# A change to a kernel

A Trainium2 kernel in raw Bass. Each change is traced through the code before it is run; then its result is given, and at the end why.

## The inputs

From the reference program:

~~~python
kernel_name = 'mk_gnn_preln_d1_gnn_r32_4738a3'
~~~

The reference program's inputs, by name, type and shape:

~~~text
x: float32 [3125, 128]
src: int32 [103125]
dst: int32 [103125]
L0_gnn_W_in: float32 [128, 256]
L0_gnn_b_in: float32 [256]
L0_gnn_router_W: float32 [3, 512, 8]
L0_gnn_router_b: float32 [3, 8]
L0_gnn_weak_W: float32 [3, 4, 256, 256]
L0_gnn_weak_b: float32 [3, 4, 256]
L0_gnn_strong_W1: float32 [3, 4, 256, 512]
L0_gnn_strong_b1: float32 [3, 4, 512]
L0_gnn_strong_W2: float32 [3, 4, 512, 256]
L0_gnn_strong_b2: float32 [3, 4, 256]
L0_gnn_conf_W: float32 [3, 256, 1]
L0_gnn_conf_b: float32 [3, 1]
L0_gnn_W_out: float32 [256, 128]
L0_gnn_b_out: float32 [128]
~~~

## The kernel

This version passes the check below. Parts that the changes do not touch are left out, as marked.

~~~python
import concourse.bass as bass
from concourse import mybir
from contextlib import ExitStack
F32 = mybir.dt.float32
F32R = mybir.dt.float32r
BF16 = mybir.dt.bfloat16
F16 = mybir.dt.float16
I32 = mybir.dt.int32
U32 = mybir.dt.uint32
ACT = mybir.ActivationFunctionType
ALU = mybir.AluOpType
AX = mybir.AxisListType
P = 128
EPS = 1e-5
def gnn_program(nc, x, edges, dst, w_in, b_in, route_w, route_b, pieces, weak_b, b1, b2, w_out, b_out, out):
    N, IN = x.shape
    E = edges.shape[0]
    LAYERS, _, KR, NE1 = route_w.shape
    NE = NE1 - 1
    NWEAK = weak_b.shape[1]
    NSTRONG = NE - NWEAK
    WQ = pieces.shape[1]
    KH = KR // 2
    H = KH * P
    KF = b1.shape[2] // NSTRONG
    OUT = w_out.shape[2]
    NB = (N + P - 1) // P
    LROWS = N - (NB - 1) * P
    WIN = 16
    CH = 5
    PCH = 2
    CAP = CH * P
    GROUPS = (N + WIN - 1) // WIN
    GP = P // WIN
    GBODY = 2 * GP
    SLOTS = GBODY * CH
    MW = NB * WIN
# ... lines 38 to 49 stand in the diff
    starts_dram = nc.dram_tensor("starts_scratch", (2 * P,), I32)
    at_upper_dram = nc.dram_tensor("at_upper_scratch", (NB, P, NB * P), BF16)
    slot_x = nc.dram_tensor("slot_inputs", (XROWS, H), F32)
    slot_y = nc.dram_tensor("slot_results", (YROWS, H), F32)
    with ExitStack() as ctx:
        def sb(name, shape, dt, c=ctx):
            return c.enter_context(nc.sbuf_tensor(name, list(shape), dt))
        def sem(name):
            return ctx.enter_context(nc.semaphore(name))
        h_hi = sb("h_hi", [P, NB, H], F32R)
        h_lo = sb("h_lo", [P, NB, H], F32R)
        h_logits = sb("h_logits", [P, NB, NE1], F32)
        rdeg = sb("rdeg", [P, NB], F32)
        route_sb = sb("route_sb", [P, LAYERS, KR, NE1], F32)
        route_b_sb = sb("route_b_sb", [1, LAYERS, NE1], F32)
# ... lines 65 to 69 left out
        region_0 = sb("region_0", [P, NE], F32)
# ... lines 71 to 73 left out
        bank = [ctx.enter_context(nc.psum_tensor(f"bank{i}", [P, 512], F32)) for i in range(8)]
        held = sem("held")
        def hold(eng, s, value):
            eng.wait_ge(s, value)
            eng.sem_inc(held, 1)
# ... lines 79 to 84 left out
        def parts_of_block(dve, b, u):
# ... lines 86 to 88 left out
            nc.vector.tensor_tensor(lo, h_new[:, u], hi, ALU.subtract).then_inc(parts_done, 1)
        def keep_block(act, n, b, u, logits=True):
# ... lines 91 to 94 left out
            if logits:
                hold(act, hl_done, n + 3)
                nc.scalar.activation(h_logits[:, bass.ds(b, 1)].rearrange("p o e -> p (o e)"),
                                     bank[4 + u][:, 0:NE1], ACT.Copy).then_inc(hl_kept, 1)
# ... lines 99 to 114 left out
        with ExitStack() as c1:
# ... lines 116 to 143 left out
            ed = sb1("ed", [P, 2, SLOTS, 2], I32)
# ... lines 145 to 148 left out
            col = sb1("col", [P, SLOTS], F32)
# ... lines 150 to 168 left out
            y_ready = sem("y_ready")
# ... lines 170 to 179 left out
            ed_in = [sem("ed_in0"), sem("ed_in1")]
            keys_ready = sem("keys_ready")
# ... lines 182 to 188 left out
            piece_free = sem("piece_free")
# ... lines 190 to 194 left out
            BODIES = TRIPS
            @block.sync
            def _(sp):
                sp.dma_start(x_all[:, 0:NB - 1], x[0:(NB - 1) * P, :].rearrange("(b p) f -> p b f", p=P)).then_inc(x_in, 16)
                sp.wait_ge(s_zero, 1)
                sp.dma_start(x_all[0:LROWS, NB - 1], x[(NB - 1) * P:N, :]).then_inc(x_in, 16)
# ... lines 201 to 204 left out
                sp.dma_start(b_in_sb[:], b_in.rearrange("(o f) -> o f", o=1).to_broadcast([P, H])).then_inc(s_wait, 16)
# ... lines 206 to 214 left out
                def fetch(b, par, count):
                    hold(sp, keys_ready, b + 1)
                    with sp.Fori(0, count) as g:
                        first = sp.value_load(start_row[0:1, bass.ds(b * GBODY + g, 1)], min_val=0, max_val=E - CAP)
                        sp.dma_start(ed[:, par, bass.ds(g * CH, CH), :],
                                     edges[bass.ds(first, CAP), :].rearrange("(p k) two -> p k two", k=CH)
                                     ).then_inc(ed_in[par], 16)
                def store(k, slot, uses):
                    hold(sp, rdeg_ready, k + 3)
                    sp.dma_start(at_dram[bass.ds(k, 1)].rearrange("o p c -> p (o c)"),
                                 piece[:, slot].rearrange("p s d -> p (s d)")).then_inc(at_stored[slot], 16)
# ... lines 226 to 239 stand in the diff
                    if par == 0:
                        sp.wait_ge(ed_in[0], 16 * GBODY * (BODIES // 2))
                        fetch(BODIES, 0, LASTG)
                store(NB - 1, 0, BODIES + 1)
            @block.gpsimd
            def _(pool):
# ... lines 246 to 265 left out
                nc.gpsimd.affine_select(out=identf[:], in_=identf[:], compare_op=ALU.not_equal, fill=1.0,
                                        base=0, pattern=[[-1, P]], channel_multiplier=1)
                nc.gpsimd.affine_select(out=before_b[:], in_=before_b[:], compare_op=ALU.is_gt, fill=0.0,
                                        base=0, pattern=[[1, P]], channel_multiplier=-1)
                pool.drain().then_inc(s_const, 1)
                pool.wait_ge(idx_ready, 1)
                for k in range(2):
                    nc.gpsimd.indirect_dma_start(
                        out=rows_i[:, k, :], out_offset=None, in_=dst.rearrange("(p k) -> p k", p=ROWS),
                        in_offset=bass.IndirectOffsetOnAxis(ap=row_idx[:, k:k + 1], axis=0),
                        bounds_check=ROWS - 1, oob_is_err=False).then_inc(rows_in[k], 16)
# ... lines 277 to 292 left out
            def _(act):
                act.sem_inc(win_evac, 4)
                act.sem_inc(hT_ready, 2)
                act.sem_inc(hl_kept, 2)
                act.sem_inc(h0_ready, 2)
                act.wait_ge(s_const, 1)
                act.wait_ge(var_ready, 1)
                nc.scalar.activation(std[:], mv[:, :, 1], ACT.Sqrt, bias=epsc[:, 0:1]).then_inc(std_ready, 1)
                def relu(b):
                    act.wait_ge(yT_done, b + 1)
                    act.wait_ge(proj_done, b + 1)
                    nc.scalar.activation(h0[:, b % 2], bank[b % 2][:, 0:P], ACT.Relu).then_inc(h0_ready, 1)
# ... lines 305 to 309 left out
                def evacuate(n, gi, slot):
                    act.wait_ge(win_done, n + 5)
                    nc.scalar.activation(piece[:, slot, :, (gi % GP) * WIN:(gi % GP + 1) * WIN],
                                         bank[gi % 4][:, 0:MW].rearrange("p (s d) -> p s d", d=WIN),
                                         ACT.Copy).then_inc(win_evac, 1)
# ... lines 315 to 327 stand in the diff
                act.wait_ge(s_cleared, 4 * BODIES * 16)
            @block.vector
            def _(dve):
                dve.sem_inc(keys_ready, 2)
                dve.sem_inc(rdeg_ready, 2)
# ... lines 333 to 347 left out
                nc.vector.tensor_scalar(row_idx[:], full_rows[:], float(ROWS - 1), None, ALU.min).then_inc(idx_ready, 1)
# ... lines 349 to 351 left out
                for b in range(NB):
                    nc.vector.tensor_scalar(x_all[:, b, :], x_all[:, b, :], mv[:, b, 0:1], rstd[:, b:b + 1],
                                            ALU.subtract, ALU.mult).then_inc(y_ready, 1)
# ... lines 355 to 363 left out
                nc.vector.tensor_scalar(start_i[:], start_f[:], float(E - CAP), None, ALU.min).then_inc(start_ready, 1)
# ... lines 365 to 372 left out
                def keys(b, par, n):
# ... lines 374 to 386 left out
                    dve.drain().then_inc(keys_ready, 1)
# ... lines 388 to 402 left out
                def reciprocal_degree(k, slot):
# ... lines 404 to 406 left out
                    nc.vector.reciprocal(rdeg[:, bass.ds(k, 1)], rdeg[:, bass.ds(k, 1)]).then_inc(rdeg_ready, 1)
                with dve.Fori(0, BODIES // 2) as i:
                    for par in range(2):
                        dve.wait_ge(ed_in[par], 16 * GBODY * (i + 1))
# ... lines 411 to 416 left out
                dve.wait_ge(ed_in[0], 16 * (GBODY * (BODIES // 2) + LASTG))
# ... lines 418 to 426 left out
            def _(pe):
                pe.sem_inc(win_done, 4)
                pe.sem_inc(proj_done, 2)
                pe.sem_inc(hT_done, 2)
                pe.sem_inc(hl_done, 2)
                pe.sem_inc(deg_done, 2)
# ... lines 433 to 438 left out
                def transpose_x(b):
                    pe.wait_ge(y_ready, b + 1)
# ... lines 441 to 486 left out
        with ExitStack() as cg:
# ... lines 488 to 522 left out
            def _(sp):
# ... lines 524 to 526 left out
                with sp.Else():
                    sp.dma_start(g_ed[:], edges.rearrange("(p k) two -> p k two", p=ROWS)).then_inc(g_in, 16)
                    sp.sem_inc(g_free, 1)
                    with sp.Fori(0, NB) as b:
# ... lines 531 to 536 left out
                        sp.sem_inc(g_free, 1)
# ... lines 538 to 551 left out
            def _(dve):
# ... lines 553 to 555 left out
                with dve.Else():
                    dve.sem_inc(g_taken, 1)
                    dve.wait_ge(g_const, 1)
                    dve.wait_ge(g_in, 16)
                    src, to = g_ed[:, :, 0], g_ed[:, :, 1]
# ... lines 561 to 601 left out
            def _(pe):
# ... lines 603 to 605 left out
                with pe.Else():
                    pe.sem_inc(g_mult, 1)
# ... lines 608 to 614 left out
                    with pe.Fori(0, NB) as b:
                        hold(pe, g_taken, b + 1)
                        edge_of_block(True)
                        with pe.Fori(0, NCH) as c:
# ... lines 619 to 621 left out
                                nc.tensor.matmul(bank[j][:, 0:w], g_hot_s[:], g_hot_m[:, 512 * j:512 * j + w],
                                                 start=False, stop=False, skip_group_check=True)
                            nc.tensor.matmul(bank[BANKS][:, 0:1], g_hot_d[:], onesb[0:ROWS, 0:1], start=False, stop=False,
# ... lines 625 to 635 stand in the diff
        GFIRST, GOTHER = (NB - 1) // GOT + 1, (NB - 1) // GOT
        FIRST, SECOND = TRIPS + 1, TRIPS
        SC = 5
        assert NB % SC == 0
        def join(eng, n):
            eng.drain().then_inc(phase_end, 1)
# ... lines 642 to 653 stand in the diff
                for v in range(GOT):
                    collect(pool, y_got, l, GOT * i + v, v)
            collect(pool, y_got, l, NB - 1, 0, LROWS)
        def combine(dve, y_got, l, b, v, i, rows=P):
            n = NB * (l + 1) + b
            R = slice(0, rows)
            hold(dve, got[v], 32 * ((GOTHER if v else GFIRST) * l + i + 1))
            hold(dve, hT_done, n + 1)
            for k, part in enumerate((h_hi, h_lo)):
                nc.vector.scalar_tensor_tensor(y_got[R, v, k], y_got[R, v, k], g_all[R, bass.ds(b, 1), k],
                                               part[R, bass.ds(b, 1)].rearrange("p o f -> p (o f)"), ALU.mult, ALU.add)
            dve.drain()
            nc.vector.tensor_tensor(h_new[R, v % 2], y_got[R, v, 0], y_got[R, v, 1], ALU.add).then_inc(new_ready, 1)
        def in_pairs(eng, step):
            with eng.Fori(0, TRIPS) as i:
                for u in range(2):
                    step(2 * i + u, u, i)
            step(NB - 1, 0, TRIPS)
        with ExitStack() as c2:
            def sb2(name, shape, dt):
                return sb(name, shape, dt, c2)
# ... lines 675 to 687 stand in the diff
            stage = stage_f[:].rearrange("p (u f) -> p u f", u=2)
            x_rows = stage_f[:, 0:2 * H].rearrange("p (s f) -> p s f", s=2)
            v = stage_f[:, 2 * H:2 * H + 2 * TOK].rearrange("p (u n) -> p u n", u=2)
            w_hi = sb2("w_hi", [P, WQ, 512], F32R)
            w_lo = sb2("w_lo", [P, WQ, 512], F32R)
            bias = sb2("bias", [P, NE, H], F32)
            b1_sb = sb2("b1_sb", [P, NSTRONG * KF], F32)
            lg = sb2("lg", [P, NE1], F32)
            top = sb2("top", [P, 8], F32)
            idx = sb2("idx", [P, 8], U32)
# ... lines 698 to 709 left out
            slot_now = sb2("slot_now", [P, 2, 2], U32)
# ... lines 711 to 713 left out
            shift = sb2("shift", [P, NE], F32)
            taken = sb2("taken", [P, NE], F32)
            taken_i = sb2("taken_i", [P, NE], I32)
# ... lines 717 to 720 left out
            plan = sb2("plan", [1, 4 * NE], I32)
            zeroed = sem("zeroed")
# ... lines 723 to 731 left out
            agg_ready = sem("agg_ready")
            agg_free = sem("agg_free")
# ... lines 734 to 746 left out
            xl_ready = sem("xl_ready")
            unit_done = sem("unit_done")
            hi_ready = sem("hi_ready")
# ... lines 750 to 774 stand in the diff
                    join(eng, 3 * l + 1)
                    phase_b(l, False)
                    join(eng, 3 * l + 2)
                    phase_c(l)
                    join(eng, 3 * l + 3)
                phase_a(LAYERS - 1)
                join(eng, 3 * LAYERS - 2)
                phase_b(LAYERS - 1, True)
            assert TRIPS - 1 == 1 + WQ // 2
            def blocks_of_a(eng, step):
                step(0, 0, 0, None, 0)
                step(0, 1, 1, None, 1)
                with eng.Fori(1, TRIPS - 1) as i:
                    step(i, 2 * i, 0, 2 * i - 2, None)
                    step(i, 2 * i + 1, 1, 2 * i - 1, None)
                step(TRIPS - 1, NB - 3, 0, None, None)
                step(TRIPS - 1, NB - 2, 1, None, None)
                step(TRIPS, NB - 1, 0, None, NB - 1)
            def uses(l, b_turn, u):
                return (SECOND if u else FIRST) * l + b_turn
            @block.sync
            def _(sp):
# ... lines 797 to 813 left out
                def phase_a(l):
# ... lines 815 to 818 left out
                    def fast(i, b, u, q, end):
                        if end not in (0, 1):
                            load(b, u, uses(l, i, u))
# ... lines 822 to 833 left out
                def phase_b(l, last):
                    def rows(X, first):
                        hold(sp, xT_done, X + 1)
                        sp.dma_start(x_rows[:], slot_x[bass.ds(first, TOK), :].rearrange("(s p) f -> p s f", p=P)
# ... lines 838 to 875 stand in the diff
                act.sem_inc(aT_ready, 2)
# ... lines 877 to 887 stand in the diff
                        nc.scalar.activation(w_hi[:, bass.ds(q, 1)].rearrange("p o f -> p (o f)"), stage[:, u],
                                             ACT.Copy).then_inc(w_hi_done, 1)
                    def convert(m, u, use, upper=False):
                        hold(act, at_in[u], 16 * (use + 1))
                        hold(act, pass_done, m + 1)
                        at = at_in_sb[:, u].rearrange("p s d -> p (s d)")
                        if upper:
                            at = at.bitcast(BF16)
                        for c in range(NB // SC):
                            cols = slice(c * SC * P, (c + 1) * SC * P)
                            last = nc.scalar.activation(at_r[:, u].rearrange("p s d -> p (s d)")[:, cols], at[:, cols],
                                                        ACT.Copy)
                            last.then_inc(at_ready, 1)
                        act.drain().then_inc(at_used[u], 1)
                    def transposed(b, u):
                        hold(act, aT_done, NB * l + b + 1)
                        nc.scalar.activation(aT[:, u].rearrange("p k n -> p (k n)"), bank[2 + u][:, 0:H], ACT.Copy
# ... lines 905 to 908 left out
                    def fast(i, b, u, q, end):
# ... lines 910 to 913 left out
                        if end != NB - 1:
                            convert(NB * l + b + 1, 1 - u, uses(l, i + u, 1 - u))
                        if end != 0:
                            exponentials(b - 1)
                    def general(i, b, u, q, end):
                        n = NB * l + b
                        convert(2 * n, 0, n)
                        convert(2 * n + 1, 1, n, upper=True)
# ... lines 922 to 926 left out
                    with act.If(slow == 0):
                        convert(NB * l, 0, uses(l, 0, 0))
                        blocks_of_a(act, fast)
                    with act.Else():
                        blocks_of_a(act, general)
                    act.nop()
# ... lines 933 to 963 stand in the diff
            @block.vector
            def _(dve):
                dve.sem_inc(combined, GOT)
                dve.sem_inc(w_split, 2)
                dve.sem_inc(agg_ready, 2)
                dve.sem_inc(lg_taken, 1)
                dve.sem_inc(lo_ready, 2)
                dve.sem_inc(y_ready, 2)
                dve.wait_ge(zeroed, 1)
                def phase_a(l):
                    nc.vector.tensor_copy(next_slot[:], region_0[:])
                    dve.drain()
                    def weights(u, q):
                        hold(dve, w_hi_done, WQ * l + q + 1)
                        at = bass.ds(q, 1)
                        nc.vector.tensor_tensor(w_lo[:, at].rearrange("p o f -> p (o f)"), stage[:, u],
                                                w_hi[:, at].rearrange("p o f -> p (o f)"), ALU.subtract).then_inc(w_split, 1)
                    def mean(b, u):
# ... lines 982 to 988 stand in the diff
                        dve.wait_ge(lg_done, n + 1)
                        nc.vector.tensor_tensor(lg[:], bank[4][:, 0:NE1],
                                                h_logits[:, bass.ds(b, 1)].rearrange("p o e -> p (o e)"), ALU.add
# ... lines 992 to 994 left out
                        nc.vector.tensor_scalar(dz[:, 1:2], lg[:, NE:NE1], -1.0, None, ALU.mult)
                        dve.drain()
                        nc.vector.max_index(idx[:], top[:], lg[:, 0:NE])
                        nc.vector.tensor_tensor(dz[:, 0:1], top[:, 1:2], top[:, 0:1], ALU.subtract)
# ... lines 999 to 1007 left out
                        R = slice(0, LROWS if last else P)
                        nc.vector.tensor_tensor(member[R], hots[R, 0], hots[R, 1], ALU.add).then_inc(member_ready, 1)
                    def place(b, u):
                        n = NB * l + b
                        hold(dve, ex_ready, n + 1)
                        nc.vector.tensor_scalar(den[:], ex[:], 1.0, None, ALU.add)
# ... lines 1014 to 1016 left out
                        nc.vector.tensor_tensor(gt[:, 0:1], rec[:, 0:1], rec[:, 1:2], ALU.mult)
                        hold(dve, rank_done, n + 1)
                        nc.vector.tensor_tensor(pos[:], bank[5][:, 0:NE], next_slot[:], ALU.add)
                        dve.drain()
                        nc.vector.tensor_tensor(gt[:, 1:2], gt[:, 0:1], ex[:, 0:1], ALU.mult)
                        nc.vector.tensor_tensor(prod[:], hots[:], pos[:].unsqueeze(1).to_broadcast([P, 2, NE]), ALU.mult)
                        nc.vector.tensor_tensor(next_slot[:], bank[5][:, NE:2 * NE], next_slot[:], ALU.add)
                        dve.drain()
# ... lines 1025 to 1030 stand in the diff
                    def step(i, b, u, q, end):
                        mean(b, u)
                        if q is not None:
                            weights(u, q)
                        if end != 0:
                            place(b - 1, 1 - u)
                        choose(b, end == NB - 1)
                    blocks_of_a(dve, step)
# ... lines 1039 to 1047 stand in the diff
                    nc.vector.tensor_copy(sums[0][:, NE:2 * NE], plan_f[:, 0:NE])
                    dve.drain()
                    for k, step_ in enumerate((1, 2, 4)):
                        a, b = sums[k % 2], sums[(k + 1) % 2]
                        nc.vector.tensor_tensor(b[:, NE:2 * NE], a[:, NE:2 * NE], a[:, NE - step_:2 * NE - step_], ALU.add)
                        dve.drain()
                    s = sums[1]
                    nc.vector.tensor_scalar(plan_f[:, NE:2 * NE], s[:, NE - 1:2 * NE - 1], tiles_before[:, 0:1], None, ALU.add)
# ... lines 1056 to 1062 stand in the diff
                    nc.vector.tensor_tensor(tiles_before[:], tiles_before[:], s[:, 2 * NE - 1:2 * NE], ALU.add)
                    dve.drain()
                    nc.vector.tensor_copy(plan[:], plan_f[0:1, :])
# ... lines 1066 to 1068 left out
                    nc.vector.tensor_tensor(moved[:], moved[:], shift[:].unsqueeze(1).to_broadcast([P, 2 * NB, NE]), ALU.mult)
                    dve.drain()
                    nc.vector.tensor_reduce(idx_all[:], moved[:], AX.X, ALU.add)
# ... lines 1072 to 1101 stand in the diff
                        combine(dve, y_got, l, b, v, i, rows)
                        dve.drain().then_inc(combined, 1)
                        parts_of_block(dve, b, v % 2)
                    with dve.Fori(0, (NB - 1) // GOT) as i:
                        for v in range(GOT):
                            step(GOT * i + v, v, i)
                    step(NB - 1, 0, (NB - 1) // GOT, LROWS)
                layers(phase_a, phase_b, phase_c, dve)
            @block.tensor
            def _(pe):
                slow = pe.value_load(slow_flag[0:1, 0:1], min_val=0, max_val=1)
                pe.sem_inc(pass_done, 2)
                pe.sem_inc(xT_done, 1)
                def phase_a(l):
# ... lines 1116 to 1137 left out
                    def aggregate(i, b, u, end, both):
# ... lines 1139 to 1156 left out
                        pe.sem_inc(agg_done, 1)
# ... lines 1158 to 1161 left out
                    pe.nop()
                    ranks(NB - 2)
                    transpose_mean(NB - 1, 0)
# ... lines 1165 to 1186 stand in the diff
                                last.then_inc(y_done, 1)
                            return
# ... lines 1189 to 1201 stand in the diff
                                if s == 0:
                                    hold(pe, lo_ready, KF * S + f + 3)
                                q = NWEAK + KH * NSTRONG + (e - NWEAK) * (KF // 2) + f // 2
                                cols = slice((f % 2) * H, (f % 2 + 1) * H)
                                for j, (a, w) in enumerate(((act_hi, w_hi), (act_lo, w_hi), (act_hi, w_lo))):
                                    last = nc.tensor.matmul(bank[3 + s][:, 0:H], a[:, f, s * P:(s + 1) * P],
# ... lines 1208 to 1214 stand in the diff
                        n = NB * (l + 1) + b
                        transpose_block(pe, n, u)
                        logits_of_block(pe, n, u, l + 1)
                    in_pairs(pe, step)
                layers(phase_a, phase_b, phase_c, pe)
        with ExitStack() as c3:
            L = LAYERS - 1
            x_all = sb("x_out", [P, NB, OUT], F32, c3)
            y_got = sb("y_got", [P, GOT, 2, H], F32, c3)
            w_out_sb = sb("w_out_sb", [P, KH, OUT], F32, c3)
# ... lines 1225 to 1233 left out
            def _(sp):
                sp.dma_start(x_all[:, 0:NB - 1], x[0:(NB - 1) * P, :].rearrange("(b p) f -> p b f", p=P)).then_inc(o_in, 16)
                sp.dma_start(x_all[0:LROWS, NB - 1], x[(NB - 1) * P:N, :]).then_inc(o_in, 16)
# ... lines 1237 to 1243 left out
                sp.dma_start(out[(NB - 1) * P:N, :], x_all[0:LROWS, NB - 1]).then_inc(o_stored, 16)
# ... lines 1245 to 1258 left out
            def _(dve):
                dve.sem_inc(o_ready, 2)
# ... lines 1261 to 1265 left out
                def finish(b, u, rows=P):
                    hold(dve, o_done, b + 1)
                    at = x_all[0:rows, bass.ds(b, 1)].rearrange("p o f -> p (o f)")
                    nc.vector.tensor_tensor(at, at, bank[4 + u][0:rows, 0:OUT], ALU.add).then_inc(o_ready, 1)
# ... lines 1270 to 1296 left out
def kernel(**inputs):
# ... lines 1298 to 1301 left out
    L, NS, H, F = a["strong_W1"].shape
    NW = a["weak_W"].shape[1]
    NE = NW + NS
# ... lines 1305 to 1308 left out
    first = a["strong_W1"].reshape(L, NS * 2, P, F)
# ... lines 1310 to 1332 left out
~~~

## The check

Each version is built for the chip and then run in the instruction-level simulator with its race detector on. The run must end, and the outputs must be finite and agree with the reference within bounds. A version can fail by a data race, a semaphore race, a deadlock, NaN or inf, wrong values, a read of memory that it has not written, or a refusal by the build. The simulator fills memory that was never written with NaN and refuses most reads of bytes that still belong to an earlier tile.

## Change 1, to the kernel above

~~~diff
--- before.py
+++ after.py
@@ -38,12 +38,13 @@
     ROWS = 125
     ROWLEN = E // ROWS
     TOK = 2 * P
-    REGION = -(-N // TOK) * TOK
+    PAIR = 2 * TOK
+    REGION = -(-N // PAIR) * PAIR
     TRIPS = (NB - 1) // 2
     XR = -(-(NE * REGION + TOK) // (2 * TRIPS * P))
     XROWS = XR * 2 * TRIPS * P
-    LTILES = 2 * N // TOK + NE
-    YR = -(-(LTILES + 1) * TOK // (2 * TRIPS * P))
+    LPAIRS = (2 * N + NE * (PAIR - 1)) // PAIR
+    YR = -(-(LPAIRS * PAIR + TOK) // (2 * TRIPS * P))
     YROWS = YR * 2 * TRIPS * P
     assert ROWS * ROWLEN == E and NB % 2 == 1 and KH == 2 and WQ <= 2 * TRIPS and WQ % 2 == 0
     at_dram = nc.dram_tensor("at_scratch", (NB, P, NB * P), F16)
@@ -226,14 +227,14 @@
                     hold(sp, at_stored[slot], 16 * uses)
                     sp.sem_inc(piece_free, 1)
                 sp.sem_inc(piece_free, 2)
-                fetch(0, 0, GBODY)
-                fetch(1, 1, GBODY)
+                fetch(0, 0, GBODY // 2)
+                fetch(1, 1, GBODY // 2)
                 with sp.Fori(0, BODIES // 2 - 1) as i:
                     for par in range(2):
                         store(4 * i + 2 * par, 0, 2 * i + par + 1)
                         store(4 * i + 2 * par + 1, 1, 2 * i + par + 1)
                         hold(sp, ed_in[par], 16 * GBODY * (i + 1))
-                        fetch(2 * i + 2 + par, par, GBODY)
+                        fetch(2 * i + 2 + par, par, GBODY // 2)
                 for par in range(2):
                     store(NB - 5 + 2 * par, 0, BODIES - 1 + par)
                     store(NB - 4 + 2 * par, 1, BODIES - 1 + par)
@@ -315,13 +316,31 @@
                 def clear(slots, per, k):
                     act.dma_start(slots[bass.ds(k * per * P, per * P), :].rearrange("(p r) f -> p r f", p=P),
                                   zero[:].unsqueeze(1).to_broadcast([P, per, H])).then_inc(s_cleared, 16)
-                with act.Fori(0, BODIES) as i:
+                def fetch(b, par, g):
+                    first = act.value_load(start_row[0:1, bass.ds(b * GBODY + g, 1)], min_val=0, max_val=E - CAP)
+                    act.dma_start(ed[:, par, g * CH:(g + 1) * CH, :],
+                                  edges[bass.ds(first, CAP), :].rearrange("(p k) two -> p k two", k=CH)
+                                  ).then_inc(ed_in[par], 16)
+                act.wait_ge(start_in, 16)
+                for par in range(2):
+                    for g in range(GBODY // 2, GBODY):
+                        fetch(par, par, g)
+                def turn(b, par, more):
+                    if more:
+                        hold(act, keys_ready, b + 3)
                     for k in range(2):
-                        clear(slot_x, XR, 2 * i + k)
-                        clear(slot_y, YR, 2 * i + k)
-                        act.wait_ge(piece_free, 2 * i + k + 1)
+                        clear(slot_x, XR, 2 * b + k)
+                        clear(slot_y, YR, 2 * b + k)
+                        act.wait_ge(piece_free, 2 * b + k + 1)
                         for gi in range(GP):
-                            evacuate((2 * i + k) * GP + gi, gi, k)
+                            if more and gi % 2:
+                                fetch(b + 2, par, GBODY // 2 + (k * GP + gi) // 2)
+                            evacuate((2 * b + k) * GP + gi, gi, k)
+                with act.Fori(0, BODIES // 2 - 1) as i:
+                    for par in range(2):
+                        turn(2 * i + par, par, True)
+                for par in range(2):
+                    turn(BODIES - 2 + par, par, False)
                 act.wait_ge(piece_free, NB)
                 for gi in range(LASTG):
                     evacuate(2 * BODIES * GP + gi, gi, 0)
@@ -625,11 +644,12 @@
                                              skip_group_check=True).then_inc(g_mult, 1)
                         edge_of_block(False).then_inc(g_sum, 1)
                 pe.nop()
+        slot_here = sem("slot_here")
         combined = sem("combined")
         phase_end = sem("phase_end")
         g_all = sb("g_all", [P, NB, 2], F32)
         slots_all = sb("slots_all", [P, 2 * NB], U32)
-        slot_get = sb("slot_get", [P, 2, 2], U32)
+        slot_get = sb("slot_get", [P, 4, 2], U32)
         GOT = 4
         assert (NB - 1) % GOT == 0
         got = [sem(f"got{i}") for i in range(GOT)]
@@ -642,12 +662,12 @@
             hold(eng, phase_end, 5 * n)
         def collect(pool, y_got, l, b, v, rows=P):
             hold(pool, combined, NB * l + b + 1)
-            nc.gpsimd.tensor_copy(slot_get[:, v % 2], slots_all[:, bass.ds(2 * b, 2)])
-            pool.drain()
+            nc.gpsimd.tensor_copy(slot_get[:, v], slots_all[:, bass.ds(2 * b, 2)]).then_inc(slot_here, 1)
+            hold(pool, slot_here, NB * l + b + 1)
             for k in range(2):
                 nc.gpsimd.indirect_dma_start(
                     out=y_got[0:rows, v, k], out_offset=None, in_=slot_y[:],
-                    in_offset=bass.IndirectOffsetOnAxis(ap=slot_get[0:rows, v % 2, k:k + 1], axis=0),
+                    in_offset=bass.IndirectOffsetOnAxis(ap=slot_get[0:rows, v, k:k + 1], axis=0),
                     bounds_check=YROWS - 1, oob_is_err=False).then_inc(got[v], 16)
         def collect_all(pool, y_got, l):
             with pool.Fori(0, (NB - 1) // GOT) as i:
@@ -675,13 +695,15 @@
             at_in_sb = sb2("at_in_sb", [P, 2, NB, P], F16)
             shared = sb2("shared", [P, 2 * NB * P], F32R)
             at_r = shared[:].rearrange("p (u s d) -> p u s d", u=2, d=P)
-            x_hi = shared[:, 0:KH * TOK].rearrange("p (k n) -> p k n", k=KH)
-            x_lo = shared[:, KH * TOK:2 * KH * TOK].rearrange("p (k n) -> p k n", k=KH)
-            act_hi = shared[:, 2 * KH * TOK:2 * KH * TOK + KF * TOK].rearrange("p (k n) -> p k n", k=KF)
-            act_lo = shared[:, (2 * KH + KF) * TOK:(2 * KH + KF) * TOK + KF * TOK].rearrange("p (k n) -> p k n", k=KF)
+            parts = shared[:, 0:4 * KH * TOK].rearrange("p (u h k n) -> p u h k n", u=2, h=2, k=KH)
+            x_hi, x_lo = parts[:, :, 0], parts[:, :, 1]
+            acts = shared[:, 4 * KH * TOK:4 * KH * TOK + 2 * KF * TOK].rearrange("p (h k n) -> p h k n", h=2, k=KF)
+            act_hi, act_lo = acts[:, 0], acts[:, 1]
             pool_f = sb2("phase_buffer", [P, 8 * H], F32)
             agg = pool_f[:, 0:2 * H].rearrange("p (u f) -> p u f", u=2)
             aT = pool_f[:, 2 * H:4 * H].rearrange("p (u k n) -> p u k n", u=2, k=KH)
+            AGG = 4
+            agg_out = pool_f[:, 4 * H:8 * H].rearrange("p (u f) -> p u f", u=AGG)
             y_sb = pool_f[:, 4 * H:8 * H].rearrange("p (u s f) -> p u s f", u=2, s=2)
             y_got = pool_f[:].rearrange("p (u k f) -> p u k f", u=GOT, k=2)
             stage_f = sb2("stage", [P, 2 * 512], F32)
@@ -750,25 +772,27 @@
             lo_ready = sem("lo_ready")
             y_done = sem("y_done")
             y_ready = sem("y_ready2")
-            y_out = sem("y_out")
+            y_out = [sem("y_out0"), sem("y_out1")]
+            x_bank = (0, 7)
             unit_bank = (1, 2, 5, 6)
             block = c2.enter_context(nc.Block())
             def each_expert(eng, tile, last=None):
-                def planned(k, e):
-                    return eng.value_load(plan[0:1, k * NE + e:k * NE + e + 1], min_val=0, max_val=LAYERS * LTILES)
+                def planned(k, e, most):
+                    return eng.value_load(plan[0:1, k * NE + e:k * NE + e + 1], min_val=0, max_val=most)
                 for e in range(NE):
-                    count = eng.value_load(plan[0:1, e:e + 1], min_val=1, max_val=REGION // TOK)
-                    base = planned(1, e)
-                    sbase = planned(2, e) if e >= NWEAK else 0
-                    lbase = eng.value_load(plan[0:1, 3 * NE + e:3 * NE + e + 1], min_val=0, max_val=LTILES - 1)
+                    count = eng.value_load(plan[0:1, e:e + 1], min_val=1, max_val=REGION // PAIR)
+                    base = planned(1, e, LAYERS * LPAIRS)
+                    sbase = planned(2, e, LAYERS * LPAIRS) if e >= NWEAK else 0
+                    lbase = planned(3, e, LPAIRS - 1)
                     with eng.Fori(0, count) as t:
-                        Y = nc.s_assert_within(lbase + t, 0, LTILES - 1, skip_runtime_bounds_check_because=
-                                               "the layer's tiles are at most LTILES")
-                        tile(e, t, base + t, sbase + t, Y)
+                        Y = nc.s_assert_within(lbase + t, 0, LPAIRS - 1, skip_runtime_bounds_check_because=
+                                               "the layer's pairs are at most LPAIRS")
+                        for p in range(2):
+                            tile(e, t, p, 2 * (base + t) + p, 2 * (sbase + t) + p, base + t, Y)
                 if last is not None:
                     last(base + count)
             def first_tile(eng):
-                return eng.value_load(plan[0:1, NE:NE + 1], min_val=0, max_val=LAYERS * LTILES)
+                return 2 * eng.value_load(plan[0:1, NE:NE + 1], min_val=0, max_val=LAYERS * LPAIRS)
             def layers(phase_a, phase_b, phase_c, eng):
                 with eng.Fori(0, LAYERS - 1) as l:
                     phase_a(l)
@@ -838,38 +862,52 @@
                                      ).then_inc(x_in2, 16)
                     if not last:
                         load_first(l + 1)
-                    each_expert(sp, lambda e, t, G, S, Y: rows(G + l, t * TOK + REGION * e),
-                                lambda G: rows(G + l, XROWS - TOK))
+                    each_expert(sp, lambda e, t, p, G, S, pair, Y: rows(G + l, t * PAIR + (REGION * e + p * TOK)),
+                                lambda pairs: rows(2 * pairs + l, XROWS - TOK))
                 load_first(0)
                 layers(phase_a, phase_b, lambda l: None, sp)
             @block.gpsimd
             def _(pool):
-                pool.sem_inc(agg_free, 2)
+                pool.sem_inc(agg_free, AGG)
                 nc.gpsimd.memset(pool_f[:], 0.0)
                 for t in (sums[0], sums[1], tiles_before, strong_shift, plan_f):
                     nc.gpsimd.memset(t[:], 0.0)
-                pool.drain().then_inc(zeroed, 1)
+                pool.drain()
+                for p in range(2):
+                    nc.gpsimd.dma_start(slot_y[YROWS - (2 - p) * P:YROWS - (1 - p) * P, :], y_sb[:, p, 0]
+                                        ).then_inc(y_out[p], 16)
+                    pool.wait_ge(y_out[p], 16)
+                pool.sem_inc(zeroed, 1)
                 def phase_a(l):
                     nc.gpsimd.dma_start(bias[:, 0:NWEAK, :], weak_b[bass.ds(l, 1)].to_broadcast([P, NWEAK, H])
                                         ).then_inc(small_in, 16)
                     nc.gpsimd.dma_start(bias[:, NWEAK:NE, :], b2[bass.ds(l, 1)].to_broadcast([P, NSTRONG, H])
                                         ).then_inc(small_in, 16)
                     nc.gpsimd.dma_start(b1_sb[:], b1[bass.ds(l, 1)].rearrange("o p u -> p (o u)")).then_inc(small_in, 16)
-                    def scatter(b, u, uses, rows=P):
+                    def scatter(b, v, rows=P):
                         n = NB * l + b
                         hold(pool, slot_ready, n + 1)
                         for k in range(2):
                             nc.gpsimd.indirect_dma_start(
-                                out=slot_x[:], out_offset=bass.IndirectOffsetOnAxis(ap=slot_now[0:rows, u, k:k + 1], axis=0),
-                                in_=agg[0:rows, u], in_offset=None, bounds_check=XROWS - 1, oob_is_err=False
+                                out=slot_x[:], out_offset=bass.IndirectOffsetOnAxis(ap=slot_now[0:rows, v % 2, k:k + 1], axis=0),
+                                in_=agg_out[0:rows, v], in_offset=None, bounds_check=XROWS - 1, oob_is_err=False
                                 ).then_inc(scattered, 16)
                         hold(pool, scattered, 32 * (n + 1))
                         pool.sem_inc(agg_free, 1)
-                    with pool.Fori(0, TRIPS) as i:
-                        for u in range(2):
-                            scatter(2 * i + u, u, i)
-                    scatter(NB - 1, 0, TRIPS, LROWS)
-                layers(phase_a, lambda l, last: None, lambda l: collect_all(pool, y_got, l), pool)
+                    with pool.Fori(0, (NB - 1) // AGG) as i:
+                        for v in range(AGG):
+                            scatter(AGG * i + v, v)
+                    scatter(NB - 1, 0, LROWS)
+                def phase_b(l, last):
+                    def store(e, t, p, G, S, pair, Y):
+                        hold(pool, y_ready, 2 * G + 4)
+                        nc.gpsimd.dma_start(slot_y[bass.ds(Y * PAIR + p * TOK, TOK), :].rearrange("(s p) f -> p s f", p=P),
+                                            y_sb[:, p]).then_inc(y_out[p], 16)
+                    def stored(pairs):
+                        for p in range(2):
+                            hold(pool, y_out[p], 16 * (pairs + 1))
+                    each_expert(pool, store, stored)
+                layers(phase_a, phase_b, lambda l: collect_all(pool, y_got, l), pool)
             @block.scalar
             def _(act):
                 slow = act.value_load(slow_flag[0:1, 0:1], min_val=0, max_val=1)
@@ -877,11 +915,6 @@
                 act.sem_inc(hi_ready, KF)
                 for u in range(2):
                     act.sem_inc(at_used[u], 1)
-                act.wait_ge(zeroed, 1)
-                for u in range(2):
-                    act.dma_start(slot_y[YROWS - TOK:YROWS, :].rearrange("(s p) f -> p s f", p=P), y_sb[:, u]
-                                  ).then_inc(y_out, 16)
-                    act.wait_ge(y_out, 16 * (u + 1))
                 def phase_a(l):
                     def weights(i, u, q):
                         hold(act, w_in_[u], 16 * (WQ // 2 * l + i))
@@ -933,31 +966,26 @@
                     transposed(NB - 1, 0)
                     exponentials(NB - 1)
                 def phase_b(l, last):
-                    def upper(X):
+                    def upper(X, p):
                         act.wait_ge(xT_done, X + 2)
-                        nc.scalar.activation(x_hi[:].rearrange("p k n -> p (k n)"), bank[0][:], ACT.Copy
+                        nc.scalar.activation(x_hi[:, p].rearrange("p k n -> p (k n)"), bank[x_bank[p]][:], ACT.Copy
                                              ).then_inc(xh_ready, 1)
-                    def tile(e, t, G, S, Y):
-                        X = G + l
+                    def tile(e, t, p, G, S, pair, Y):
                         if e < NWEAK:
-                            hold(act, y_done, 2 * G + 2)
-                        else:
-                            for f in range(KF):
-                                hold(act, unit_done, KF * S + f + 1)
-                                act.wait_ge(lo_ready, KF * S + f + 1)
-                                src = bank[unit_bank[f]][:, 0:TOK]
-                                col = (e - NWEAK) * KF + f
-                                nc.scalar.activation(v[:, f % 2], src, ACT.Relu, bias=b1_sb[:, col:col + 1])
-                                nc.scalar.activation(act_hi[:, f], src, ACT.Relu, bias=b1_sb[:, col:col + 1])
-                                act.drain().then_inc(hi_ready, 1)
-                        upper(X + 1)
-                        hold(act, y_ready, 2 * G + 4)
-                        hold(act, y_out, 16 * (G + 2))
-                        act.dma_start(slot_y[bass.ds(Y * TOK, TOK), :].rearrange("(s p) f -> p s f", p=P),
-                                      y_sb[:, bass.ds(G % 2, 1)].rearrange("p o s f -> p (o s) f")).then_inc(y_out, 16)
+                            upper(G + l + 1, 1 - p)
+                            return
+                        for f in range(KF):
+                            hold(act, unit_done, KF * S + f + 1)
+                            act.wait_ge(lo_ready, KF * S + f + 1)
+                            src = bank[unit_bank[f]][:, 0:TOK]
+                            col = (e - NWEAK) * KF + f
+                            nc.scalar.activation(v[:, f % 2], src, ACT.Relu, bias=b1_sb[:, col:col + 1])
+                            nc.scalar.activation(act_hi[:, f], src, ACT.Relu, bias=b1_sb[:, col:col + 1]
+                                                 ).then_inc(hi_ready, 1)
+                        upper(G + l + 1, 1 - p)
                     hold(act, small_in, 48 * (l + 1))
-                    upper(first_tile(act) + l)
-                    each_expert(act, tile, lambda G: hold(act, y_out, 16 * (G + 2)))
+                    upper(first_tile(act) + l, 0)
+                    each_expert(act, tile)
                 def phase_c(l):
                     in_pairs(act, lambda b, u, uses: keep_block(act, NB * (l + 1) + b, b, u))
                 layers(phase_a, phase_b, phase_c, act)
@@ -982,7 +1010,9 @@
                         n = NB * l + b
                         hold(dve, agg_done, n + 1)
                         hold(dve, agg_free, n + 1)
-                        nc.vector.tensor_scalar(agg[:, u], bank[u][:, 0:H], rdeg[:, bass.ds(b, 1)], None, ALU.mult
+                        nc.vector.tensor_scalar(agg[:, u], bank[u][:, 0:H], rdeg[:, bass.ds(b, 1)], None, ALU.mult)
+                        nc.vector.tensor_scalar(agg_out[:, bass.ds(b % AGG, 1)].rearrange("p o f -> p (o f)"),
+                                                bank[u][:, 0:H], rdeg[:, bass.ds(b, 1)], None, ALU.mult
                                                 ).then_inc(agg_ready, 1)
                     def choose(b, last=False):
                         n = NB * l + b
@@ -1025,6 +1055,7 @@
                         nc.vector.tensor_reduce(slot_f[:], prod[:], AX.X, ALU.add)
                         nc.vector.tensor_copy(g_all[:, bass.ds(b, 1)].rearrange("p o k -> p (o k)"), gt[:])
                         dve.drain()
+                        hold(dve, agg_free, n + AGG - 1)
                         nc.vector.tensor_copy(slot_now[:, u], slot_f[:])
                         nc.vector.tensor_copy(slots_f[:, bass.ds(2 * b, 2)], slot_f[:])
                         dve.drain().then_inc(slot_ready, 1)
@@ -1039,9 +1070,9 @@
                     place(NB - 1, 0)
                     nc.vector.tensor_tensor(taken[:], next_slot[:], region_0[:], ALU.subtract)
                     dve.drain()
-                    nc.vector.tensor_scalar(taken_i[:], taken[:], float(TOK - 1), None, ALU.add)
-                    dve.drain()
-                    nc.vector.tensor_scalar(taken_i[:], taken_i[:], TOK.bit_length() - 1, None, ALU.logical_shift_right)
+                    nc.vector.tensor_scalar(taken_i[:], taken[:], float(PAIR - 1), None, ALU.add)
+                    dve.drain()
+                    nc.vector.tensor_scalar(taken_i[:], taken_i[:], PAIR.bit_length() - 1, None, ALU.logical_shift_right)
                     dve.drain()
                     nc.vector.tensor_scalar(plan_f[:, 0:NE], taken_i[:], 1.0, None, ALU.max)
                     dve.drain()
@@ -1056,7 +1087,7 @@
                     nc.vector.tensor_tensor(strong_shift[:], strong_shift[:], s[:, NE + NWEAK - 1:NE + NWEAK], ALU.add)
                     dve.drain()
                     nc.vector.tensor_copy(plan_f[:, 3 * NE:4 * NE], s[:, NE - 1:2 * NE - 1])
-                    nc.vector.scalar_tensor_tensor(shift[:], s[:, NE - 1:2 * NE - 1], float(TOK), region_0[:],
+                    nc.vector.scalar_tensor_tensor(shift[:], s[:, NE - 1:2 * NE - 1], float(PAIR), region_0[:],
                                                    ALU.mult, ALU.subtract)
                     nc.vector.tensor_scalar(plan_f[:, 2 * NE + NWEAK:3 * NE], plan_f[:, NE + NWEAK:2 * NE],
                                             strong_shift[:, 0:1], None, ALU.subtract)
@@ -1072,30 +1103,30 @@
                     dve.drain()
                     nc.vector.tensor_tensor(slots_all[:], slots_f[:], idx_all[:], ALU.add)
                 def phase_b(l, last):
-                    def lower(X):
+                    def lower(X, p):
                         hold(dve, xh_ready, X + 1)
-                        nc.vector.tensor_tensor(x_lo[:].rearrange("p k n -> p (k n)"), bank[0][:],
-                                                x_hi[:].rearrange("p k n -> p (k n)"), ALU.subtract).then_inc(xl_ready, 1)
-                    def results(e, G):
-                        hold(dve, y_out, 16 * (G + 1))
+                        nc.vector.tensor_tensor(x_lo[:, p].rearrange("p k n -> p (k n)"), bank[x_bank[p]][:],
+                                                x_hi[:, p].rearrange("p k n -> p (k n)"), ALU.subtract
+                                                ).then_inc(xl_ready, 1)
+                    def results(e, G, p, pair):
+                        hold(dve, y_out[p], 16 * (pair + 1))
                         for s in range(2):
-                            y = y_sb[:, bass.ds(G % 2, 1), s].rearrange("p o f -> p (o f)")
                             hold(dve, y_done, 2 * G + s + 1)
-                            i = nc.vector.tensor_tensor(y, bank[3 + s][:, 0:H], bias[:, e], ALU.add)
+                            i = nc.vector.tensor_tensor(y_sb[:, p, s], bank[3 + s][:, 0:H], bias[:, e], ALU.add)
                             if e < NWEAK:
                                 dve.drain()
-                                i = nc.vector.tensor_scalar(y, y, 0.0, None, ALU.max)
+                                i = nc.vector.tensor_scalar(y_sb[:, p, s], y_sb[:, p, s], 0.0, None, ALU.max)
                             i.then_inc(y_ready, 1)
-                    def tile(e, t, G, S, Y):
+                    def tile(e, t, p, G, S, pair, Y):
                         if e >= NWEAK:
                             for f in range(KF):
                                 hold(dve, hi_ready, KF * S + f + KF + 1)
                                 nc.vector.tensor_tensor(act_lo[:, f], v[:, f % 2], act_hi[:, f], ALU.subtract
                                                         ).then_inc(lo_ready, 1)
-                        lower(G + l + 1)
-                        results(e, G)
+                        lower(G + l + 1, 1 - p)
+                        results(e, G, p, pair)
                     hold(dve, small_in, 48 * (l + 1))
-                    lower(first_tile(dve) + l)
+                    lower(first_tile(dve) + l, 0)
                     each_expert(dve, tile)
                 def phase_c(l):
                     def step(b, v, i, rows=P):
@@ -1165,22 +1196,22 @@
                     logits(NB - 1, 0)
                     ranks(NB - 1)
                 def phase_b(l, last):
-                    def transposes(X):
+                    def transposes(X, p):
                         hold(pe, x_in2, 16 * (X + 1))
                         for k in range(KH):
                             for s in range(2):
-                                last = nc.tensor.transpose(bank[0][:, k * TOK + s * P:k * TOK + (s + 1) * P],
+                                last = nc.tensor.transpose(bank[x_bank[p]][:, k * TOK + s * P:k * TOK + (s + 1) * P],
                                                            x_rows[:, s, k * P:(k + 1) * P], identf[:])
                         last.then_inc(xT_done, 1)
-                    def tile(e, t, G, S, Y):
+                    def tile(e, t, p, G, S, pair, Y):
                         X = G + l
                         pe.wait_ge(xl_ready, X + 1)
                         if e < NWEAK:
-                            transposes(X + 1)
+                            transposes(X + 1, 1 - p)
                             for s in range(2):
                                 hold(pe, y_ready, 2 * G + s + 1)
                                 terms = [(a, w, k) for k in range(KH)
-                                         for a, w in ((x_hi, w_hi), (x_hi, w_lo), (x_lo, w_hi))]
+                                         for a, w in ((x_hi[:, p], w_hi), (x_hi[:, p], w_lo), (x_lo[:, p], w_hi))]
                                 for j, (a, w, k) in enumerate(terms):
                                     last = nc.tensor.matmul(bank[3 + s][:, 0:H], a[:, k, s * P:(s + 1) * P],
                                                             w[:, e, k * H:(k + 1) * H], start=(j == 0), stop=(j == 5))
@@ -1189,13 +1220,13 @@
                         for f in range(KF):
                             hold(pe, hi_ready, KF * S + f + 1)
                             terms = [(w, a, k) for k in range(KH)
-                                     for w, a in ((w_hi, x_hi), (w_hi, x_lo), (w_lo, x_hi))]
+                                     for w, a in ((w_hi, x_hi[:, p]), (w_hi, x_lo[:, p]), (w_lo, x_hi[:, p]))]
                             for j, (w, a, k) in enumerate(terms):
                                 last = nc.tensor.matmul(bank[unit_bank[f]][:, 0:TOK],
                                                         w[:, NWEAK + KH * (e - NWEAK) + k, f * P:(f + 1) * P],
                                                         a[:, k, :], start=(j == 0), stop=(j == 5))
                             last.then_inc(unit_done, 1)
-                        transposes(X + 1)
+                        transposes(X + 1, 1 - p)
                         for s in range(2):
                             hold(pe, y_ready, 2 * G + s + 1)
                             for f in range(KF):
@@ -1208,7 +1239,7 @@
                                                             w[:, q, cols], start=(f + j == 0),
                                                             stop=(f == KF - 1 and j == 2))
                             last.then_inc(y_done, 1)
-                    transposes(first_tile(pe) + l)
+                    transposes(first_tile(pe) + l, 0)
                     each_expert(pe, tile)
                 def phase_c(l):
                     def step(b, u, uses):
~~~

### Trace

1. Hunks in order.
 - PAIR=512, REGION, LPAIRS, YR: DRAM sizes.
 - SP fetches 8 of 16 groups per body; ACT fetches the rest. Touches `ed`, `ed_in`, `keys_ready`, `start_in`.
 - `slot_here` replaces a Pool drain; `slot_get` has 4 slots.
 - `shared` is re-cut with x parts doubled; `agg_out` (4 slots) lies over `y_sb`.
 - `y_out` becomes a pair and `x_bank=(0,7)`; `each_expert` works in pairs.
 - Pool writes the zero rows, scatters from `agg_out` and stores results. ACT loses its `zeroed` wait, its stores, a `y_done` hold and a drain.
 - DVE writes `agg` and `agg_out`, and holds on `agg_free` in `place`. Plan arithmetic uses PAIR. PE uses x buffer p.

2. Sizes. The asserts (NB odd, NB % 5 == 0, (NB-1) % 4 == 0, TRIPS-1 == 1+WQ//2) fit NB=25, TRIPS=BODIES=12, WQ=20. GP=8 and GBODY=16. With KF=4 (one `unit_bank` entry per f) and TOK=256, `shared` holds 6400 elements. x takes 4*2*256=2048 and acts 2*4*256=2048, so 4096 fits. `agg_out` is 4H columns in 4 slots. SBUF grows by 16 bytes for `slot_get`.

3. Are all groups fetched? SP has g 0..7. ACT's prologue has g 8..15 for bodies 0 and 1. In `turn`, odd gi gives 8+(k*8+gi)//2: k=0 gives 8,9,10,11 and k=1 gives 12,13,14,15. Loop bodies 0..9 fetch 2..11; bodies 10 and 11 pass more=False. SP still fetches all LASTG groups. Each body adds 16*16=256, which is the DVE wait `16 * GBODY * (i + 1)`.

4. Can ACT overwrite `ed` early? Body b+2 waits `hold(act, keys_ready, b + 3)`. With the initial 2 that means keys(b) has drained, and keys(b) comes after DVE's full `ed_in` wait. So all 256 increments of body b have landed before any of body b+2.
 SP's own `hold(sp, ed_in[par], ...)` may run beside ACT's later increments. Its threshold was already reached by body b's increments alone, so no different increments can meet it. Neither queue's order is relied on, because only full totals are waited for. Two HWDGE queues now raise one semaphore; the Trainium skill's DMA page warns about partial counts filling in from another transfer, and the full sum excludes that here.

5. `act.wait_ge(start_in, 16)`: the `start_in` increments are left out. Whether 16 means the row has been loaded cannot be read from the page. Does ACT block DVE? Keys(b) needs ACT's fetch from turn b-2 or the prologue, which precedes turn b. No cycle shows in the printed lines.

6. `collect`: the copy increments `slot_here`, and the hold is NB*l+b+1, matching one increment per call. Slot v is reused at b+4 behind `combined` (initial 4), hence after combine(b) waited `got`. Block 24 and the next layer's block 0 both use v=0, but `join` lies between them.

7. `agg_out`: `agg_free` starts at 4. `mean` at n waits n+1, so scatter n-4 has finished. b%4 equals the scatter's v, and b=24 gives 0 in both.
 Is `agg[:, u]` still protected against PE now that the depth is 4? Before mean(b), DVE ran choose(b-1), which waits `lg_done` for b-1. PE's logits for b-1 follow the transposes of b-2, so it is protected.
 Bank u is read twice, and `agg_ready` rides on the second read. Both instructions are on the in-order DVE queue.

8. `slot_now[:, u]`: `hold(dve, agg_free, n + AGG - 1)` means 4+scatters >= n+3, so scatter n-2 is complete. At n=0 it needs 3 of 4. Scatter n-2 needs only place(n-2), so there is no cycle. The hold closes this reuse.

9. Removed ACT `zeroed` wait: ACT's only printed write in `pool_f` is `aT`, behind `aT_done`. PE transposes `agg`, which DVE writes after `dve.wait_ge(zeroed, 1)`. Pool raises `zeroed` after its drain and both zero stores. Those stores cover YROWS-256..-128 and -128..YROWS, the same 256 rows as before.

10. Plan. taken+511 shifted right by 9 is the pair count, and shift uses s*512. G=2(base+t)+p and S=2(sbase+t)+p count tiles; strong_shift is in pairs, so S is consistent. SP rows start at t*512+REGION*e+p*256, inside a REGION that is a multiple of 512. Y ends at LPAIRS*512 at most.
 Does LPAIRS bound the sum? With E0 empty experts forced to 1, the sum is at most (2N+511*NE+E0)/512, whose whole part is LPAIRS for N=3125 and NE=8. Ordinary routing leaves room.

11. x buffers. Banks 0 and 7 are apart from units (1,2,5,6) and y (3,4). transposes(X+1,1-p) overwrites the bank of X-1. PE first waits xl_ready >= X+1, so lower(X), and lower(X-1) before it, has finished.
 ACT's upper(X+1,1-p) waits xT_done >= X+3. Those transposes follow tile G-1's matmuls, and the TensorE page says matmuls complete in program order. So dropping `y_done` leaves no overwrite of parts being read. `x_lo` follows through `xh_ready`. The tail tile uses buffer 0 after p=1, and the next layer restarts on 0 past the joins.

12. Dropped `act.drain()` before `hi_ready`: v is written by the activation before the signalling one. The PSUM page describes ScalarE's queue as strict FIFO with engine-attached updates firing on completion, so the second's completion follows the first. The residual risk is a detector that wants a signal on each write. Counts are unchanged at one per f. ACT writes v[f%2] again only after `lo_ready` KF*S+f+1 (initial 2), which means lo(f-2) is done.

13. y stores: DVE waits y_out[p] >= 16*(pair+1), the initial one plus all earlier pairs. Pool waits y_ready >= 2G+4, which is 2 initial plus 2(G+1). `stored` waits 16*(pairs+1), the exact total, before the join and before `y_got` reuses the bytes. At weak tile 0, transposes, upper and lower precede the y matmuls and results; nothing waits backwards.

14. Weighing. No certain fault appears. The riskiest accesses are v under the single `hi_ready` and ACT's overwrite of x parts. The first is closed by `.then_inc(hi_ready, 1)` on the later FIFO instruction, the second by `act.wait_ge(xT_done, X + 2)`. Less sure are the unseen `start_in` count and the shared `ed_in`. The forecast is a pass.

Verdict before the run: it passes the check (chance of passing: 72 in 100).

### Result

The version passed the check.

## Why change 1 passed

A near version failed with a data race:

~~~text
RaceCondition: Single-core race (core 0)
WRITE(phase_buffer) without proper synchronization with prior op READ(phase_buffer) that updates y_out0 to 16, but this WRITE only waited on y_out0 >= 0. The prior op is SDMA packets on SWDGE queue 0 (qPoolDynamic) engines 0,1,2,3,4,5,6,7,8,9,10,11,12,13,14,15 (#2 on engine 0).
Prior Instruction I-5085 :  PL DMACopy out=[dt.float32@slot_results_set+3080192:[[256, 128], [1, 256]]] in=[dt.float32@phase_buffer_set+1024:[[2048, 128], [1, 256]]] queue=qPoolDynamic mode=Copy oob_is_err=True cce_op=AluOpType.bypass single_packet=False ant_dge_precooked=False  update:S[y_out0]+=16
[cut]
~~~

From that version to this one:

~~~diff
--- before.py
+++ after.py
@@ -873,9 +873,10 @@
                 for t in (sums[0], sums[1], tiles_before, strong_shift, plan_f):
                     nc.gpsimd.memset(t[:], 0.0)
-                pool.drain().then_inc(zeroed, 1)
+                pool.drain()
                 for p in range(2):
                     nc.gpsimd.dma_start(slot_y[YROWS - (2 - p) * P:YROWS - (1 - p) * P, :], y_sb[:, p, 0]
                                         ).then_inc(y_out[p], 16)
                     pool.wait_ge(y_out[p], 16)
+                pool.sem_inc(zeroed, 1)
                 def phase_a(l):
                     nc.gpsimd.dma_start(bias[:, 0:NWEAK, :], weak_b[bass.ds(l, 1)].to_broadcast([P, NWEAK, H])
~~~

The most fragile place is `agg_out`, columns 4H to 8H of `pool_f`, laid over `y_sb`. The Pool's first zero store reads `y_sb[:, 0, 0]`, the same bytes as `agg_out` slot 0, which DVE writes in its first `mean`. `pool.sem_inc(zeroed, 1)` now follows `pool.wait_ge(y_out[p], 16)` for both p, so DVE's `dve.wait_ge(zeroed, 1)` covers both DMA reads.

The near version attached `zeroed` to the drain ahead of the stores. Its message names a store reading `phase_buffer` at element 1024, which is 4H with H = 256, and updating `y_out0`. The later write waited only for `y_out0 >= 0`. The message does not print the writer; likely it is DVE's `agg_out` write for block 0, whose holds `agg_done` and `agg_free` say nothing about that DMA.

In the kernel before change 1, ACT stored from `y_sb` after `zeroed`, while phase A used only `agg` and `aT` below 4H. Separate bytes protected those stores there. The rule comes from the message and the DMA page: data has landed only at the full 16 increments, so a compute engine's write over a DMA's source must be ordered behind them. `agg_free` orders later reuse against the scatters.

On a chip. No chip run of this version is shown, and a pass in the simulator leaves that open.

The trace in hindsight. The forecast was right. Step 9 decided it: "Pool raises `zeroed` after its drain and both zero stores". It stopped short of the reason, since it named DVE's write of `agg`, whose bytes no zero store reads, and not `agg_out`, though step 1 had put `agg_out` over `y_sb`. Step 14 therefore ranked other accesses as riskiest.

The recounts hold: 256 increments per body, scatter n-4 for `mean`, scatter n-2 for `slot_now`, and 16*(pair+1) for `y_out[p]`.

Step 5 left `start_in` open, and step 7's order of PE logits after transposes rests on left-out lines. The pass settles both for the simulator, as well as step 12's doubt about one signal for two writes and step 4's shared `ed_in`.

To carry over. When a new buffer is laid over bytes that a start-up DMA reads, check that the semaphore releasing the first writer is raised after that DMA's full completion count, not merely after the memset's drain.
